# A change to a kernel

A Trainium2 kernel in raw Bass. Each change is traced through the code before it is run; then its result is given, and at the end why.

## The inputs

The reference program's inputs, by name, type and shape:

~~~text
x: float32 [1250, 1024]
src: int32 [20000]
dst: int32 [20000]
edge_weight: float32 [20000]
L0_gnn_wenc: float32 [500, 1024]
L0_gnn_benc: float32 [500]
L0_gnn_wdec: float32 [1024, 500]
L0_gnn_bdec: float32 [1024]
L0_gnn_conv_weight: float32 [500, 500]
L0_gnn_lin_weight: float32 [500, 500]
L0_ffn_rhs: float32 [1024, 1024]
L1_gnn_W1: float32 [1024, 512]
L1_gnn_b1: float32 [512]
L1_gnn_Wg: float32 [4, 1024, 1]
L1_gnn_bg: float32 [4, 1]
L1_ffn_W_r: float32 [1024, 1024]
L1_ffn_W_k: float32 [1024, 1024]
L1_ffn_W_v: float32 [1024, 1024]
L1_ffn_mu_r: float32 [1024]
L1_ffn_mu_k: float32 [1024]
~~~

## The kernel

This version passes the check below. Parts that the changes do not touch are left out, as marked.

~~~python
from contextlib import ExitStack
import concourse.bass as bass
from concourse import mybir
F32 = mybir.dt.float32
BF16 = mybir.dt.bfloat16
F32R = mybir.dt.float32r
I32 = mybir.dt.int32
I16 = mybir.dt.int16
ALU = mybir.AluOpType
ACT = mybir.ActivationFunctionType
AX = mybir.AxisListType
N, D, E = 1250, 1024, 20000
TN = 125
NT = N // TN
CH = E // TN
EMB = 500
MB = EMB // TN
KD = D // 128
H = 512
STEPS = 4
W = 22
NWIN = -(-N // W)
PADN = 1275
HALF = 512
MAGIC = float(3 << 22)
EPS = 1e-5
COLS = [(0, 418), (418, 416), (834, 416)]
RING = 5
PARTS = 3 * NT
SLOTS = 4
DENSE = 3 * MB * KD + NT * MB
EARLY = 4
LN_AT = {t: 4 + 4 * (t - EARLY) for t in range(EARLY, NT)}
UNROLLED = 28
STAGED = 5
GROUPS = [(0, 4), (4, 4), (8, 2)]
HALVES = 2
HT = NT // HALVES
HN = HT * TN
BLOCKS = 3 * KD
HP = HN + 1
HGROUPS = [(0, 314), (314, 312)]
REAL = [(0, 314), (314, 311)]
OPERAND = [0, 1, 1, 0]
MIX_AT = {5: (0, 1, 2, 3), 6: (4, 5, 6), 7: (7,)}
STORES = [(0, 4), (4, 6), (6, 8)]
ARENA = 52360
SPLIT = 35744
def group_end(n):
    return KD * min(n + 1, 12) + MB * max(n + 1 - 12, 0)
def tiles_for(n):
    return -(-n // TN)
def build(nc, x, src, dst, edge_w, wenc_t, benc, wdec_t, bdec, conv, lin_t, rhs, W1, b1, Wg, bg,
          W_ffn, mu_r, mu_k, out):
    with ExitStack() as ctx:
        def sem(name):
            return ctx.enter_context(nc.semaphore(name))
        def sb(name, shape, dt=F32):
            return ctx.enter_context(nc.sbuf_tensor(name, shape, dt))
# ... lines 60 to 62 left out
        def own(name, off, shape, dt=F32R):
            return nc.alloc_sbuf_tensor_at(name, shape, dt, offset=arena_base + 4 * off)
        def aligned(off):
            return -(-off // 8) * 8
        def at(off, n, rows=TN):
            if off + n <= SPLIT:
                return arena_low[0:rows, off:off + n]
            return arena_high[0:rows, off - SPLIT:off - SPLIT + n]
        def tiles(off, a, b, rows=TN):
            return at(off, a * b, rows).rearrange("p (a b) -> p a b", b=b)
        edges = tiles(0, 2 * NT, PADN)
        counts = edges[:, NT:2 * NT, :]
        X = tiles(0, NT, D)
        o_tail = NT * D
        assert PADN >= N + W
        raw2 = [at(o_tail + b * D, D, 128) for b in range(2)]
        xT = tiles(o_tail, KD, TN, 128)
        o_a = aligned(2 * NT * PADN)
        xlnT = tiles(o_a, KD, N, 128)
        h2 = tiles(o_a, NT, EMB)
        qT = at(o_a, NT * KD * TN // 2, 128).bitcast(BF16).rearrange("p (t k n) -> p t k n", t=NT, k=KD)
        counts16 = at(NT * PADN, NT * N // 2).bitcast(I16).rearrange("p (s n) -> p s n", n=N)
        x_staged = tiles(NT * PADN + NT * N // 2, STAGED, D)
        assert NT * PADN + NT * N // 2 + STAGED * D <= o_a
        g_lo = own("g_lo", NT * PADN + NT * N // 2, [128, NT, H])
        g_hi = own("g_hi", o_a, [128, NT, H])
        o_b = aligned(o_a + NT * H)
        houtT = tiles(o_b, MB, N)
        state = own("state", o_b, [128, NT, H], F32)[0:TN]
        o_c = aligned(o_b + NT * H)
        assert o_c == SPLIT
        wenc = tiles(o_c, KD, EMB, 128)
        wdec = tiles(o_c, MB, D)
        w1 = tiles(o_c, KD, H, 128)
        m_scratch = own("m_scratch", o_c, [128, RING, 4 * TN], F32)
        o_hi = aligned(o_c + RING * 4 * TN)
        o_lo = aligned(o_hi + RING * 4 * TN)
        m_hi = own("m_hi", o_hi, [128, RING, 4 * TN])
        m_lo = own("m_lo", o_lo, [128, RING, 4 * TN])
        diag = tiles(o_lo + RING * 4 * TN, NT, TN)
        o_d = o_c + KD * H
        hT = tiles(o_d, MB, N)
        qR = at(o_d, KD * D // 2, 128).bitcast(BF16).rearrange("p (k n) -> p k n", k=KD)
        o_e = aligned(o_d + NT * H)
        xin = [at(o_e + b * D, D) for b in range(2)]
        y = [at(o_e + (2 + b) * D, D) for b in range(2)]
        convw = tiles(o_e, MB, EMB)
        linw = tiles(o_e + 2 * D, MB, EMB)
        raw1 = [at(o_e + b * D, D, 128) for b in range(2)]
        qtile = [at(o_e + b * D // 2, D // 2).bitcast(BF16) for b in range(2)]
        b1_row = at(o_e, H)
        tmp = [at(o_e + D + b * H, H) for b in range(2)]
        o_f = aligned(o_e + 4 * D)
        bdec_row = at(o_f, D)
        rs_row = at(o_f + D, D, 128)
        inv_row = at(o_f + 2 * D, D, 128)
        wg_row = [at(o_f + b * D, D) for b in range(2)]
        deg_sum_rows = at(o_f + 2 * D, N)
        first_counts = at(o_f + 2 * D, N // 2).bitcast(I16)
        def columns(i, k=1):
            return at(o_f + i * CH, k * CH)
        e_int = columns(0, 2).bitcast(I32).rearrange("p (a c) -> p a c", a=2)
        e_f = columns(2, 2).rearrange("p (a c) -> p a c", a=2)
        e_w = columns(4)
        w_part = columns(5, 3).rearrange("p (a c) -> p a c", a=3)
        src_lo, s0, s1, s2, key0, key = (columns(8 + i) for i in range(6))
        base_i = columns(14).bitcast(I32)
        extremes = at(o_d, 2 * CH).rearrange("p (a c) -> p a c", a=2)
        reduced = at(o_d + 2 * CH, 2 * CH).rearrange("p (a c) -> p a c", a=2)
        as_bf16 = at(o_d + 4 * CH, CH // 2).bitcast(BF16)
        hot_words = 252 + NT * W // 2
        o_hot = [o_e + 3 * D, o_e + 3 * D + hot_words, o_f + 15 * CH, o_f + 15 * CH + hot_words]
        assert len(o_hot) == SLOTS and 2 * hot_words <= D and o_hot[3] + hot_words <= ARENA
        lo_hot = [at(o, 252).bitcast(BF16).rearrange("p (a s) -> p a s", a=4) for o in o_hot]
        win_hot = [at(o + 252, NT * W // 2).bitcast(BF16) for o in o_hot]
        w_raw = [own(f"w_raw{b}", o_tail + b * D, [128, D], F32) for b in range(2)]
        o_xop = [aligned(o_tail + 2 * D), o_a]
        x_hi = [own(f"x_hi{b}", o_xop[b], [128, KD, HP]) for b in range(2)]
        x_lo = [own(f"x_lo{b}", aligned(o_xop[b] + KD * HP), [128, KD, HP]) for b in range(2)]
        o_mixed = aligned(o_xop[0] + 2 * KD * HP)
        mixed = [at(o_mixed + b * HP, HP, 128) for b in range(2)]
        o_w = [aligned(NT * PADN + NT * N // 2 + NT * H), aligned(o_f + 2 * D + 2 * HN - D)]
        w_hi = [own(f"w_hi{b}", aligned(o_e + 2 * D) + b * D, [128, D]) for b in range(2)]
        w_lo = [own(f"w_lo{b}", o_w[b], [128, D]) for b in range(2)]
        xl = tiles(o_c, KD, HN + 1, 128)
        gates = tiles(o_c + KD * (HN + 1), KD, HN, 128)
        o_mixt = o_c + KD * (2 * HN + 1)
        mixt = [at(o_mixt + b * HN, HN, 128) for b in range(2)]
        yl = [at(o_f + b * D, D) for b in range(2)]
        turn_banks = [(6, 7), (0, 1)]
        def place(c):
            return c % 2 if c < HT else 0
        prod = [at(o_f + D + b * HN, HN, 128) for b in range(2)]
        assert o_mixed + 2 * HP <= o_w[0] and o_w[0] + D <= o_a
        assert o_xop[1] + 2 * KD * HP <= SPLIT and o_mixt + 2 * HN <= o_e + 2 * D
        assert aligned(o_e + 2 * D) + 2 * D <= o_f and o_w[1] + D <= ARENA
        ident = sb("ident", [128, 128])
        identb = sb("identb", [128, 128], BF16)
        ones = sb("ones", [128, 128])
        iota = sb("iota", [128, NT * W], BF16)
        win_start = sb("win_start", [128, NWIN])
        st = sb("st", [128, 12])
        mv = sb("mv", [128, 2])
        std = sb("std", [128, 1])
        rstd = sb("rstd", [128, 1])
        eps = sb("eps", [128, 1])
        flag = sb("flag", [128, 4])
        npass_i = sb("npass_i", [128, 1], I32)
        benc_c = sb("benc_c", [128, MB])
        deg_c = sb("deg_c", [128, NT])
        dis_c = sb("dis_c", [128, NT])
        amax = sb("amax", [128, 1])
        lscale = sb("lscale", [128, NT])
        linv = sb("linv", [128, NT])
        magic = sb("magic", [128, 2])
        dot_a = sb("dot_a", [128, NT])
        dot_b = sb("dot_b", [128, NT])
        bias_b = sb("bias_b", [128, STEPS * NT])
        bg_row = sb("bg_row", [128, STEPS])
        mu = sb("mu", [128, 4, KD])
        ps = ctx.enter_context(nc.psum_tensor("ps", [128, 8, HALF], F32))
        def bank(i, n=HALF, rows=TN, o=0):
            return ps[0:rows, i, o:o + n]
        def tile_of(a, t):
            return a[:, bass.ds(t, 1), :].rearrange("p a d -> p (a d)")
        ld_edges, ld_enc, ld_conv, ld_lin, ld_dec = (sem("ld_edges"), sem("ld_enc"), sem("ld_conv"),
                                                       sem("ld_lin"), sem("ld_dec"))
# ... lines 190 to 213 left out
        bias_set, diag_set, a_row, tanh_out = sem("bias_set"), sem("diag_set"), sem("a_row"), sem("tanh_out")
        m_set, hi_set, lo_set, g_hi_set, g_lo_set = (sem("m_set"), sem("hi_set"), sem("lo_set"), sem("g_hi_set"),
                                                     sem("g_lo_set"))
        slot_free, g_mm, g_out, x3_ready = sem("slot_free"), sem("g_mm"), sem("g_out"), sem("x3_ready")
        mu_set, part_mix, mix_set, x_hi_set, x_lo_set = (sem("mu_set"), sem("part_mix"), sem("mix_set"),
                                                         sem("x_hi_set"), sem("x_lo_set"))
        half_turned, half_copied, col_set = sem("half_turned"), sem("half_copied"), sem("col_set")
        zero_col = sem("zero_col")
        w_hi_set, w_lo_set, block_mm = sem("w_hi_set"), sem("w_lo_set"), sem("block_mm")
# ... lines 223 to 230 left out
        NG = 12 + NT + 12
        NM = STEPS * PARTS
# ... lines 233 to 283 left out
            def load_weights(half, first):
                with sp.Fori(first, BLOCKS - 1, 2) as i:
                    for b in range(2):
                        sp.wait_ge(w_lo_set, half * BLOCKS + i + b - 1)
                        sp.dma_start(w_raw[b][:], W_ffn[bass.ds(i + b, 1)].rearrange("a p m -> p (a m)")
                                     ).then_inc(ld_block[b], 16)
            def store(half, d0, d1):
                sp.wait_ge(y_out, 2 * (half * KD + d1))
                nodes, columns = slice(half * HT, (half + 1) * HT), slice(d0 * 128, d1 * 128)
                sp.dma_start(out_t[:, nodes, columns], X[:, nodes, columns]).then_inc(stored, 16)
# ... lines 294 to 300 left out
        def _(pool):
# ... lines 302 to 353 left out
            def low_part(k, p):
                m = slice(0, part_list[p][2] * TN)
                pool.wait_ge(hi_set, k * PARTS + p + 1)
                pool.tensor_tensor(m_lo[0:TN, p % RING, m], m_scratch[0:TN, p % RING, m],
                                   m_hi[0:TN, p % RING, m].bitcast(F32), ALU.subtract).then_inc(lo_set, 1)
            def low_weights(i, b):
                pool.wait_ge(w_hi_set, i + 1)
                pool.tensor_tensor(w_lo[b][:], w_raw[b][:], w_hi[b][:].bitcast(F32), ALU.subtract).then_inc(w_lo_set, 1)
            def add_state(t):
                pool.wait_ge(g_out, (STEPS - 1) * NT + t + 1)
                pool.tensor_tensor(X[:, t, H:D], X[:, t, H:D], state[:, t, :], ALU.add).then_inc(x3_ready, 1)
            with pool.Fori(0, STEPS - 1) as k:
# ... lines 366 to 379 left out
        def _(dve):
            def variance(xt, n):
                dve.bn_stats(st[0:TN, 0:6], xt[:, 0:HALF]).then_inc(ln_step, 1)
                dve.bn_stats(st[0:TN, 6:12], xt[:, HALF:D]).then_inc(ln_step, 1)
                dve.wait_ge(ln_step, n * 3 + 2)
                dve.bn_aggr(mv[0:TN, :], st[0:TN, :]).then_inc(ln_var, 1)
            def inverse_deviation(n):
                dve.wait_ge(ln_std, n + 1)
                dve.reciprocal(rstd[0:TN, :], std[0:TN, :]).then_inc(ln_step, 1)
                dve.wait_ge(ln_step, n * 3 + 3)
            def stats(xt, n):
                variance(xt, n)
                inverse_deviation(n)
            def normalise(dst_ap, xt):
                dve.tensor_scalar(dst_ap, xt, mv[0:TN, 0:1], rstd[0:TN, :],
                                  ALU.subtract, ALU.mult).then_inc(ln_out, 1)
            dve.wait_ge(consts, 10)
            count = [0]
            def then(ins):
                count[0] += 1
                ins.then_inc(prep, 1)
                dve.wait_ge(prep, count[0])
# ... lines 402 to 436 left out
            def hots(c, b):
                dve.tensor_scalar(lo_hot[b][:, 3, 0:TN], iota[0:TN, 0:TN], src_lo[:, bass.ds(c, 1)], None,
                                  ALU.is_equal).then_inc(plain_ready, 1)
                dve.tensor_scalar(win_hot[b], iota[0:TN, :], key[:, bass.ds(c, 1)], None,
                                  ALU.is_equal).then_inc(hot_ready, 1)
            start_regs = [dve.alloc_register(f"start{b}") for b in range(SLOTS)]
            def windows_of(c, n):
                dve.reg_load(start_regs[0:n], base_i[0:1, bass.ds(c, n)])
                return [dve.snap(r, min_val=0, max_val=N - 1) for r in start_regs[0:n]]
            def add_chunk(start, b, i, first=False):
                dve.wait_ge(chunk_sum, i + 1)
                if not first:
                    dve.wait_ge(chunk_added, i)
                window = edges[:, :, bass.ds(start, W)]
                dve.tensor_tensor(window, bank(4 + b, 2 * NT * W).rearrange("p (a w) -> p a w", w=W),
                                  window, ALU.add).then_inc(chunk_added, 1)
            def set_window(j):
                in_pass = [0]
                def step(ins):
                    in_pass[0] += 1
                    ins.then_inc(window_set, 1)
                    dve.wait_ge(window_set, j * 9 + in_pass[0])
# ... lines 459 to 468 left out
            def first_chunks(j):
                for c in range(SLOTS):
                    hots(c, c)
                add_chunk(windows_of(0, 1)[0], 0, j * CH, first=True)
            def other_chunks(j, c0):
                with dve.Fori(c0, CH - SLOTS + 1, SLOTS) as c:
                    starts = windows_of(c - SLOTS + 1, SLOTS)
                    for b in range(SLOTS):
                        hots(c + b, b)
                        add_chunk(starts[b], (b + 1) % SLOTS, j * CH + c + b - SLOTS + 1)
                starts = windows_of(CH - SLOTS + 1, SLOTS - 1)
                for c in range(CH - SLOTS + 1, CH):
                    add_chunk(starts[c - (CH - SLOTS + 1)], c % SLOTS, j * CH + c)
                dve.wait_ge(chunk_added, j * CH + CH)
# ... lines 483 to 513 left out
            dve.wait_ge(deg_sum, 1)
            dve.tensor_scalar(deg_c[0:TN, :], bank(4, NT), 1.0, None, ALU.max).then_inc(deg_col, 1)
            dve.wait_ge(deg_root, 1)
            dve.reciprocal(dis_c[0:TN, :], deg_c[0:TN, :]).then_inc(dis_set, 1)
# ... lines 518 to 528 left out
            for t in range(NT):
                xt = X[:, t, :]
                dve.wait_ge(xb_ready, t + 1)
                for h in range(2):
                    dve.wait_ge(dec_mm, 2 * t + h + 1)
                    col = slice(h * HALF, (h + 1) * HALF)
                    xb = x_staged[:, t, col] if t < STAGED else xt[:, col]
                    dve.tensor_tensor(xt[:, col], bank(2 * (t % 2) + h), xb, ALU.add).then_inc(dec_out, 1)
                dve.wait_ge(dec_out, 2 * t + 2)
# ... lines 538 to 549 left out
            def dot_products(gt, k, t):
                for i, (dot, junk) in enumerate(((dot_a, tmp[0]), (dot_b, tmp[1]))):
                    dve.tensor_tensor_reduce(junk, gt, wg_row[k % 2][:, i * H:(i + 1) * H], 1.0, 0.0,
                                             ALU.mult, ALU.add, dot[0:TN, t:t + 1]).then_inc(dots, 1)
# ... lines 554 to 572 left out
            def graph_input(t):
                if t == 0:
                    dve.wait_ge(ld_wg[0], 16)
                    dve.wait_ge(ld_b1, 16)
                dve.wait_ge(g0_mm, t + 1)
                dve.tensor_tensor(state[:, t, :], bank(4), b1_row, ALU.add).then_inc(g0_out, 1)
                dve.wait_ge(g0_out, t + 1)
                dve.wait_ge(x2_ready, 2 * min(t + 3, NT))
                dve.wait_ge(dots, 2 * t)
                dot_products(state[:, t, :], 0, t)
# ... lines 583 to 589 left out
            def bias_and_diag(k, t0, cnt):
                dve.wait_ge(dots, 2 * (NT * k + t0 + cnt))
                dve.tensor_scalar(bias_b[0:TN, k * NT + t0:k * NT + t0 + cnt], dot_b[0:TN, t0:t0 + cnt], bg_row[0:TN, k:k + 1], None,
                                  ALU.add).then_inc(bias_set, 1)
                for t in range(t0, t0 + cnt):
                    dve.tensor_scalar(diag[:, t, :], ident[0:TN, 0:TN], dot_a[0:TN, t:t + 1], None,
                                      ALU.mult).then_inc(diag_set, 1)
            def matrix_part(k, p):
                g, t0, cnt, s = part_list[p]
                dve.wait_ge(tanh_out, k * PARTS + p + 1)
                m = m_scratch[0:TN, p % RING, 0:cnt * TN]
                dve.tensor_tensor(m, m, counts16[:, s, t0 * TN:(t0 + cnt) * TN], ALU.mult).then_inc(m_set, 1)
            def low_state(k, t):
                dve.wait_ge(g_hi_set, k * NT + t + 1)
                dve.scalar_tensor_tensor(g_lo[0:TN, t, :], state[:, t, :], dis_c[0:TN, t:t + 1],
                                         g_hi[0:TN, t, :].bitcast(F32), ALU.mult, ALU.subtract).then_inc(g_lo_set, 1)
            def new_state(k, g):
                t0, cnt = GROUPS[g]
                if k == 0 and g == 0:
                    dve.wait_ge(g0_added, NT)
                for t in range(t0, t0 + cnt):
                    if t < t0 + cnt - 1:
                        dve.wait_ge(g_mm, k * (NT - len(GROUPS)) + t - g + 1)
                    else:
                        dve.wait_ge(slot_free, k * PARTS + (g + 1) * NT)
                    dve.scalar_tensor_tensor(state[:, t, :], bank(t % 5), dis_c[0:TN, t:t + 1], state[:, t, :],
                                             ALU.mult, ALU.add).then_inc(g_out, 1)
            def next_inputs(k, g):
                t0, cnt = GROUPS[g]
                if k + 1 < STEPS:
                    dve.wait_ge(ld_wg[(k + 1) % 2], 16 * ((k + 1) // 2 + 1))
                    for t in range(t0, t0 + cnt):
                        dve.wait_ge(g_out, k * NT + t + 1)
                        dve.wait_ge(dots, 2 * ((k + 1) * NT + t))
                        dot_products(state[:, t, :], k + 1, t)
                    bias_and_diag(k + 1, t0, cnt)
            dve.wait_ge(ld_small, 48)
            for t0, cnt in GROUPS:
                bias_and_diag(0, t0, cnt)
            for k in range(STEPS):
                for p in range(PARTS):
                    if p < NT:
                        low_state(k, p)
                    matrix_part(k, p)
                    if p == RING - 1 and k:
                        new_state(k - 1, 2)
                        next_inputs(k - 1, 2)
                    if p == NT + RING - 1:
                        new_state(k, 0)
                        next_inputs(k, 0)
                    if p == 2 * NT + RING - 1:
                        new_state(k, 1)
                next_inputs(k, 1)
            dve.tensor_scalar(mu[:, 2:4, :], mu[:, 0:2, :], -1.0, 1.0, ALU.mult, ALU.add).then_inc(mu_set, 1)
            def last_norm(c):
                dve.wait_ge(x3_ready, c + 1)
                stats(X[:, c, :], c + 3 * NT)
                before = c - 1 if c < HT else c
                if before > 0:
                    dve.wait_ge(half_turned, 2 * before)
                normalise(yl[place(c)], X[:, c, :])
            def mix(m):
                which, k = m // KD % 2, m % KD
                dve.wait_ge(part_mix, m + 1)
                if m >= 2:
                    dve.wait_ge(x_lo_set, m - 1)
                dve.scalar_tensor_tensor(mixed[m % 2][:, 0:HN], xl[:, k, 1:HN + 1], mu[:, which, k:k + 1], mixt[m % 2],
                                         ALU.mult, ALU.add).then_inc(mix_set, 1)
            def low_mix(m):
                k, b = m % KD, OPERAND[m // KD]
                dve.wait_ge(x_hi_set, m + 1)
                dve.tensor_tensor(x_lo[b][:, k, :], mixed[m % 2], x_hi[b][:, k, :].bitcast(F32),
                                  ALU.subtract).then_inc(x_lo_set, 1)
            def low_act(j):
                d, (c0, cn), b = j // 2 % KD, HGROUPS[j % 2], j // (2 * KD)
                dve.wait_ge(act_hi_set, j + 1)
                dve.tensor_tensor(x_lo[b][:, d, c0:c0 + cn], mixed[j % 2][:, 0:cn],
                                  x_hi[b][:, d, c0:c0 + cn].bitcast(F32), ALU.subtract).then_inc(act_lo_set, 1)
            def add_back(n):
                half, d = divmod(n, KD)
                dve.wait_ge(turned_back, n + 1)
                col = slice(d * 128, (d + 1) * 128)
                for t0, cnt, b in ((0, 4, 4), (4, HT - 4, 5)):
                    xt = X[:, half * HT + t0:half * HT + t0 + cnt, col]
                    dve.tensor_tensor(xt, xt, bank(b, cnt * 128).rearrange("p (t f) -> p t f", t=cnt),
                                      ALU.add).then_inc(y_out, 1)
            for c in range(HT):
                last_norm(c)
                if c == 0:
                    new_state(STEPS - 1, 2)
            dve.wait_ge(slot_free, NM)
            dve.wait_ge(lo_set, NM)
            dve.memset(xl[:, :, 0:1], 0.0).then_inc(col_set, 1)
            for b in range(2):
                dve.memset(mixed[b][:, HN:HP], 0.0).then_inc(zero_col, 1)
            for m in range(KD):
                mix(m)
                if m:
                    low_mix(m - 1)
            low_mix(KD - 1)
            for half in range(HALVES):
                base = half * BLOCKS
                for d in range(KD):
                    m = (2 * half + 1) * KD + d
                    mix(m)
                    low_mix(m)
                    if half and d == 0:
                        add_back(KD - 1)
                first = half * 2 * KD
                for j in range(first, first + 2 * KD):
                    dve.wait_ge(relu_set, j + 1)
                    relu = mixed[j % 2][:, 0:HGROUPS[j % 2][1]]
                    dve.tensor_tensor(relu, relu, relu, ALU.mult).then_inc(act_set, 1)
                    if j > first:
                        low_act(j - 1)
                low_act(first + 2 * KD - 1)
                for d in range(KD):
                    n = half * KD + d
                    if half == 0 and d < HT:
                        last_norm(HT + d)
                    if half == 0:
                        for k in MIX_AT.get(d, ()):
# ... lines 712 to 727 left out
        def _(act):
            def root(n):
                act.wait_ge(ln_var, n + 1)
                act.activation(std[0:TN, :], mv[0:TN, 1:2], ACT.Sqrt, bias=eps[0:TN, :]).then_inc(ln_std, 1)
            act.wait_ge(consts, 10)
            def turned_copy(t, half, b):
                act.wait_ge(turned, 2 * t + half + 1)
                act.activation(xlnT[:, 4 * half:4 * half + 4, t * TN:(t + 1) * TN],
                               bank(b, 4 * TN, 128).rearrange("p (k n) -> p k n", k=4),
                               ACT.Copy).then_inc(turned_out, 1)
            for t in range(EARLY):
                root(t)
                for half in range(2):
                    turned_copy(t, half, 2 * (t % 2) + half)
            def weigh(c, b, i):
                act.wait_ge(plain_ready, i + 1)
                for p in range(2):
                    last = act.activation(lo_hot[b][:, p, 0:TN], lo_hot[b][:, 3, 0:TN], ACT.Copy,
                                          scale=w_part[:, p, bass.ds(c, 1)])
                last.then_inc(part01_ready, 1)
            def group_out(n):
                act.wait_ge(mm, n + 1)
                if n < 12:
                    c0, cn = COLS[n // MB]
                    m = n % MB
                    act.activation(hT[:, m, c0:c0 + cn], bank(n % 3, cn), ACT.Sigmoid,
                                   bias=benc_c[0:TN, m:m + 1]).then_inc(mm_out, 1)
                else:
                    act.activation(h2[:, n - 12, :], bank(n % 3, EMB), ACT.Copy).then_inc(mm_out, 1)
            act.wait_ge(ld_enc, 32)
            n = 0
            for c in range(CH):
                weigh(c, c % SLOTS, c)
                for t, at_chunk in LN_AT.items():
                    if c == at_chunk:
                        root(t)
                    for half in range(2):
                        if c == at_chunk + 3 + half:
                            turned_copy(t, half, 3)
                while n < 12 + NT and group_end(n) * CH <= (c - 2) * DENSE:
                    group_out(n)
                    n += 1
# ... lines 770 to 791 left out
            def round_tile(t):
                b = t % 2
                act.wait_ge(q_step, 3 * t + 3)
                act.activation(y[b], y[b], ACT.Identity, bias=magic[0:TN, 0:1],
                               scale=linv[0:TN, t:t + 1]).then_inc(q_rounded, 1)
                act.wait_ge(q_rounded, 2 * t + 1)
                if t >= 2:
                    act.wait_ge(q_turned, t - 1)
                act.activation(qtile[b], y[b], ACT.Identity, bias=magic[0:TN, 1:2]).then_inc(q_rounded, 1)
            def round_rhs(k):
                act.wait_ge(rmul, k + 1)
                act.activation(raw2[k % 2], raw2[k % 2], ACT.Identity, bias=magic[:, 0:1]).then_inc(rround, 1)
                act.wait_ge(rround, k + 1)
                act.activation(qR[:, k, :], raw2[k % 2], ACT.Identity, bias=magic[:, 1:2]).then_inc(rq, 1)
            def q_copy(t):
                act.wait_ge(q_turned, t + 1)
                turned_q = ps[:, 4, :].bitcast(BF16)[:, 0:KD * 126].rearrange("p (k n) -> p k n", k=KD)
                act.activation(qT[:, t, :, :], turned_q[:, :, 0:TN], ACT.Copy).then_inc(q_copied, 1)
            root(NT)
            for t in range(NT):
                round_tile(t)
                if t + 1 < NT:
                    root(t + NT + 1)
                if t < KD:
                    round_rhs(t)
                q_copy(t)
            def x_copy(t, first=False):
                for half in range(2):
                    if not first:
                        act.wait_ge(g0_mm, t)
                    act.wait_ge(turned, 2 * NT + 2 * t + half + 1)
                    act.activation(xT[:, 4 * half:4 * half + 4, :],
                                   bank(2 + half, 4 * TN, 128).rearrange("p (k n) -> p k n", k=4),
                                   ACT.Copy).then_inc(turned_out, 1)
            act.wait_ge(rq, KD)
            root(2 * NT)
            root(2 * NT + 1)
            x_copy(0, first=True)
            with act.Fori(1, NT - 1) as t:
                root(t + 2 * NT + 1)
                x_copy(t)
            x_copy(NT - 1)
            def high_weights(i):
                if i >= 2:
                    act.wait_ge(block_mm, 2 * (i - 1))
                act.wait_ge(ld_block[i % 2], 16 * (i // 2 + 1))
                act.activation(w_hi[i % 2][:], w_raw[i % 2][:], ACT.Copy).then_inc(w_hi_set, 1)
            def high_part(k, p, first):
                m = slice(0, part_list[p][2] * TN)
                if p >= RING or not first:
                    act.wait_ge(slot_free, k * PARTS + p - RING + 1)
                act.wait_ge(m_set, k * PARTS + p + 1)
                act.activation(m_hi[0:TN, p % RING, m], m_scratch[0:TN, p % RING, m], ACT.Copy).then_inc(hi_set, 1)
            def step(k, first):
                for p, (g, t0, cnt, s) in enumerate(part_list):
                    if g == 0:
                        if not first:
                            act.wait_ge(g_out, k * NT + s - NT + 1)
                            act.wait_ge(slot_free, k * PARTS + s - NT + 1)
                        act.activation(g_hi[0:TN, s, :], state[:, s, :], ACT.Copy,
                                       scale=dis_c[0:TN, s:s + 1]).then_inc(g_hi_set, 1)
                        for i, (first_source, _) in enumerate(GROUPS):
                            if s == first_source:
                                act.wait_ge(bias_set, k * len(GROUPS) + i + 1)
                    if s == 0:
                        act.wait_ge(a_row, k * len(GROUPS) + g + 1)
                    if p >= RING or not first:
                        act.wait_ge(lo_set, k * PARTS + p - RING + 1)
                    act.activation(m_scratch[0:TN, p % RING, 0:cnt * TN], bank(5 + g, cnt * TN), ACT.Tanh,
                                   bias=bias_b[0:TN, k * NT + s:k * NT + s + 1]).then_inc(tanh_out, 1)
                    if p:
                        high_part(k, p - 1, first)
                high_part(k, PARTS - 1, first)
            act.wait_ge(g0_out, NT)
            for k in range(STEPS):
                step(k, k == 0)
                if k == 0:
                    for b in range(2):
                        high_weights(b)
            def half_copy(c):
                j = c % HT
                for i in range(2):
                    act.wait_ge(half_turned, 2 * c + i + 1)
                    act.activation(xl[:, 4 * i:4 * i + 4, 1 + j * TN:1 + (j + 1) * TN],
                                   bank(turn_banks[place(c)][i], 4 * TN, 128).rearrange("p (k n) -> p k n", k=4),
                                   ACT.Copy).then_inc(half_copied, 1)
            def mix_term(m):
                which, k = m // KD % 2, m % KD
                if m >= 2:
                    act.wait_ge(mix_set, m - 1)
                act.activation(mixt[m % 2], xl[:, k, 0:HN], ACT.Copy,
                               scale=mu[:, 2 + which, k:k + 1]).then_inc(part_mix, 1)
            def high_mix(m):
                k, b = m % KD, OPERAND[m // KD]
                act.wait_ge(mix_set, m + 1)
                act.activation(x_hi[b][:, k, :], mixed[m % 2], ACT.Copy).then_inc(x_hi_set, 1)
            root(3 * NT)
            act.wait_ge(slot_free, NM)
            act.wait_ge(lo_set, NM)
            for c in range(HT):
                if c + 1 < HT:
                    root(3 * NT + c + 1)
                half_copy(c)
            act.wait_ge(mu_set, 1)
            act.wait_ge(zero_col, 2)
            act.wait_ge(col_set, 1)
            act.wait_ge(half_copied, 2 * HT)
            for m in range(KD):
                mix_term(m)
                if m:
                    high_mix(m - 1)
            high_mix(KD - 1)
            for half in range(HALVES):
                base = half * BLOCKS
                for d in range(KD):
                    if base + d:
                        high_weights(base + d + 1)
                    mix_term((2 * half + 1) * KD + d)
                    if d == 0:
                        if half == 0:
                            act.wait_ge(x3_ready, NT)
                        else:
                            act.wait_ge(block_mm, 2 * BLOCKS)
                    high_mix((2 * half + 1) * KD + d)
                    for g, (c0, cn) in enumerate(REAL):
                        act.wait_ge(block_mm, 2 * (base + d) + g + 1)
                        act.activation(gates[:, d, c0:c0 + cn], bank(2 * (d % 2) + g, cn, 128),
                                       ACT.Sigmoid).then_inc(gate_set, 1)
                first = half * 2 * KD
                def high_act(j):
                    d, (c0, cn) = j // 2 % KD, HGROUPS[j % 2]
                    act.wait_ge(act_set, j + 1)
                    act.activation(x_hi[half][:, d, c0:c0 + cn], mixed[j % 2][:, 0:cn],
                                   ACT.Copy).then_inc(act_hi_set, 1)
                for j in range(first, first + 2 * KD):
# ... lines 927 to 929 left out
                    if j < first + 2:
                        act.wait_ge(x_lo_set, (2 * half + 2) * KD)
                    else:
                        act.wait_ge(act_lo_set, j - 1)
                    cn = HGROUPS[j % 2][1]
# ... lines 935 to 938 left out
                for d in range(KD):
                    if half == 0 and d < HT:
                        root(3 * NT + HT + d)
                    if base + 2 * KD + d + 1 < HALVES * BLOCKS:
                        high_weights(base + 2 * KD + d + 1)
                    if half == 0:
                        if d == 0:
                            act.wait_ge(mix_set, 2 * KD)
                            act.activation(xl[:, :, 0], xl[:, :, HN], ACT.Copy).then_inc(col_set, 1)
                            act.wait_ge(col_set, 2)
                        if d < HT:
                            half_copy(HT + d)
                        for k in MIX_AT.get(d, ()):
                            if k == 0:
                                act.wait_ge(half_copied, 4 * HT)
                            mix_term(2 * KD + k)
                            high_mix(2 * KD + k)
        @block.tensor
        def _(pe):
            def turn(tile, banks, done):
                for half in range(2):
                    for k in range(4):
                        f = 4 * half + k
                        t = pe.transpose(bank(banks[half], TN, 128, k * TN), tile[:, f * 128:(f + 1) * 128],
                                         ident[0:TN, 0:TN])
                    t.then_inc(done, 1)
            pe.wait_ge(consts, 10)
            for t in range(EARLY):
                b = t % 2
                pe.wait_ge(ln_out, t + 1)
                if t >= 2:
                    pe.wait_ge(turned_out, 2 * t - 2)
                turn(y[b], (2 * b, 2 * b + 1), turned)
            def turn_beside(t, half):
                pe.wait_ge(ln_out, t + 1)
                pe.wait_ge(turned_out, 2 * t + half)
                for k in range(4):
                    f = 4 * half + k
                    last = pe.transpose(bank(3, TN, 128, k * TN), y[0][:, f * 128:(f + 1) * 128], ident[0:TN, 0:TN])
                last.then_inc(turned, 1)
            def chunk_product(b, i):
                pe.wait_ge(part01_ready, i + 1)
                pe.wait_ge(part2_ready, i + 1)
                pe.wait_ge(hot_ready, i + 1)
                for p in range(3):
                    pe.matmul(bank(4 + b, NT * W), lo_hot[b][:, p, 0:TN], win_hot[b],
                              start=(p == 0), stop=(p == 2), skip_group_check=True)
                pe.matmul(bank(4 + b, NT * W, TN, NT * W), lo_hot[b][:, 3, 0:TN], win_hot[b],
                          start=False, stop=True, skip_group_check=True).then_inc(chunk_sum, 1)
            def dense_product(i):
                if i < 12 * KD:
# ... lines 990 to 1032 left out
            def degrees():
                pe.wait_ge(deg_rows, NT - 1)
                for t in range(NT):
                    last = pe.matmul(bank(4, 1, TN, t), deg_sum_rows[:, t * TN:(t + 1) * TN], ones[0:TN, 0:1],
                                     start=True, stop=True, skip_group_check=True)
                last.then_inc(deg_sum, 1)
# ... lines 1039 to 1041 left out
            for m in range(MB):
                for i, (c0, cn) in enumerate(COLS):
                    pe.wait_ge(mm_out, n - 3)
                    for s in range(NT):
                        pe.matmul(bank(n % 4, cn), h2[:, s, m * TN:(m + 1) * TN],
                                  edges[:, s, c0:c0 + cn], start=(s == 0), stop=False)
                    if n == 12 + NT:
                        pe.wait_ge(ld_lin, 16)
                    for k in range(MB):
                        last = pe.matmul(bank(n % 4, cn), linw[:, k, m * TN:(m + 1) * TN], hT[:, k, c0:c0 + cn],
                                         start=False, stop=(k == MB - 1))
                    last.then_inc(mm, 1)
                    n += 1
                    if (m, i) == (1, 0):
                        degrees()
            def turn_q(t):
                pe.wait_ge(q_rounded, 2 * t + 2)
                if t:
                    pe.wait_ge(q_copied, t)
                for f in range(KD):
                    last = pe.transpose(ps[:, 4, :].bitcast(BF16)[:, f * 126:f * 126 + TN],
                                        qtile[t % 2][:, f * 128:(f + 1) * 128], identb[0:TN, 0:TN])
                last.then_inc(q_turned, 1)
# ... lines 1065 to 1076 left out
            def integer_product(t):
                pe.wait_ge(q_copied, t + 1)
                pe.wait_ge(int_scaled, 2 * t)
                for h in range(2):
                    for k in range(KD):
                        lhs = qT[:, bass.ds(t, 1), k, :].rearrange("p t n -> p (t n)")
                        last = pe.matmul(bank(h), lhs, qR[:, k, h * HALF:(h + 1) * HALF],
                                         start=(k == 0), stop=(k == KD - 1))
                    last.then_inc(int_mm, 1)
            def graph_input(t, first=False):
                pe.wait_ge(turned_out, 2 * NT + 2 * t + 2)
                if not first:
                    pe.wait_ge(g0_out, t)
                for k in range(KD):
                    last = pe.matmul(bank(4), xT[:, k, :], w1[:, k, :], start=(k == 0), stop=(k == KD - 1))
                last.then_inc(g0_mm, 1)
            def turn_x(t):
                pe.wait_ge(ln_out, 2 * NT + t + 1)
                pe.wait_ge(turned_out, 2 * NT + 2 * t)
                turn(y[1], (2, 3), turned)
            pe.wait_ge(rq, KD)
            pe.wait_ge(dec_out, 2 * (NT - 1))
            integer_product(0)
            turn_q(NT - 1)
            pe.wait_ge(dec_out, 2 * NT)
            integer_product(1)
            turn_x(0)
            pe.wait_ge(ld_w1, 16)
            integer_product(2)
            graph_input(0, first=True)
            turn_x(1)
            with pe.Fori(3, NT) as t:
                integer_product(t)
                graph_input(t - 2)
                turn_x(t - 1)
            graph_input(NT - 2)
            turn_x(NT - 1)
            graph_input(NT - 1)
            def target_row(k, g, first):
                t0, cnt = GROUPS[g]
                pe.wait_ge(diag_set, k * NT + t0 + cnt)
                if not first:
                    pe.wait_ge(tanh_out, (k - 1) * PARTS + (g + 1) * NT)
                for d in range(cnt):
                    last = pe.matmul(bank(5 + g, TN, TN, d * TN), ones[0:TN, 0:TN], diag[:, t0 + d, :],
                                     start=True, stop=True, skip_group_check=True)
                last.then_inc(a_row, 1)
            def group_sums(k, g, first):
                t0, cnt = GROUPS[g]
                for s in range(NT):
                    slot = (g * NT + s) % RING
                    pe.wait_ge(lo_set, k * PARTS + g * NT + s + 1)
                    if g == 0:
                        pe.wait_ge(g_lo_set, k * NT + s + 1)
                    for d in range(cnt):
                        t = t0 + d
                        if s == 0 and (t >= 5 or not first):
                            pe.wait_ge(g_out, k * NT + t - 4)
                        m = slice(d * TN, (d + 1) * TN)
                        for i, (lhs, rhs_s) in enumerate(((m_hi, g_hi), (m_hi, g_lo), (m_lo, g_hi))):
                            last = pe.matmul(bank(t % 5), lhs[0:TN, slot, m], rhs_s[0:TN, s, :],
                                             start=(s == 0 and i == 0), stop=(s == NT - 1 and i == 2))
                        if s == NT - 1 and d < cnt - 1:
                            last.then_inc(g_mm, 1)
                    last.then_inc(slot_free, 1)
            pe.wait_ge(g0_out, NT)
            for g in range(len(GROUPS)):
                target_row(0, g, True)
            group_sums(0, 0, True)
            group_sums(0, 1, True)
            with pe.Fori(1, STEPS) as k:
                target_row(k, 0, False)
                group_sums(k - 1, 2, False)
                target_row(k, 1, False)
                group_sums(k, 0, False)
                target_row(k, 2, False)
                group_sums(k, 1, False)
            group_sums(STEPS - 1, 2, False)
            def turn_half(c):
                pe.wait_ge(ln_out, c + 3 * NT + 1)
                before = c - 1 if c < HT else c
                if before > 0:
                    pe.wait_ge(half_copied, 2 * before)
                turn(yl[place(c)], turn_banks[place(c)], half_turned)
            def block(i, b, operand, bank_free, ready):
                pe.wait_ge(w_lo_set, i + 1)
                for g, (c0, cn) in enumerate(HGROUPS):
                    pe.wait_ge(*bank_free(g))
                    for k in range(KD):
                        if ready:
                            pe.wait_ge(*ready(k, g))
                        w = slice(k * 128, (k + 1) * 128)
                        for j, (lhs, rhs_s) in enumerate(((w_hi, x_hi), (w_hi, x_lo), (w_lo, x_hi))):
                            last = pe.matmul(bank(2 * b + g, cn, 128), lhs[b][:, w],
                                             rhs_s[operand][:, k, c0:c0 + cn],
                                             start=(k == 0 and j == 0), stop=(k == KD - 1 and j == 2))
                    last.then_inc(block_mm, 1)
            def blocks(base, operand, out, count, before, ready, between=None):
                for d in range(2):
                    block(base + d, d, operand, lambda g: before(d, g), ready if d == 0 else None)
                    if d == 0 and between is not None:
                        turn_back(between)
                with pe.Fori(2, KD - 1, 2) as d:
                    for b in range(2):
                        block(base + d + b, b, operand, lambda g: (out, count + 2 * (d + b - 2) + g + 1), None)
            def turn_back(n):
                pe.wait_ge(prod_set, 2 * n + 2)
                if n:
                    pe.wait_ge(y_out, 2 * n)
                for t in range(HT):
                    last = pe.transpose(bank(4 + t // 4, 128, TN, (t % 4) * 128),
                                        prod[n % 2][:, t * TN:(t + 1) * TN], ident[:, :])
                last.then_inc(turned_back, 1)
            pe.wait_ge(tanh_out, NM)
            pe.wait_ge(g_out, STEPS * NT - 2)
            for c in range(HT):
                turn_half(c)
            for half in range(HALVES):
                base, count = half * BLOCKS, half * 2 * KD
                def banks_before(d, g):
                    if half == 0:
                        return g_out, STEPS * NT
                    return prod_set, count - 3 + 2 * d + g
                blocks(base, half, gate_set, count, banks_before,
                       lambda k, g: (x_lo_set, half * 2 * KD + k + 1), KD - 1 if half else None)
                blocks(base + KD, 1 - half, relu_set, count, lambda d, g: (gate_set, count + 2 * (KD - 2 + d) + g + 1),
                       lambda k, g: (x_lo_set, (half * 2 + 1) * KD + k + 1))
                for d in range(KD):
                    def value_banks(g):
                        if d < 2:
                            return relu_set, count + 2 * (KD - 2 + d) + g + 1
                        return prod_set, count + 2 * (d - 2) + g + 1
                    block(base + 2 * KD + d, d % 2, half, value_banks,
                          (lambda k, g: (act_lo_set, count + 2 * k + g + 1)) if d == 0 else None)
                    if d:
                        turn_back(half * KD + d - 1)
                    if half == 0 and d < HT:
                        turn_half(HT + d)
            turn_back(HALVES * KD - 1)
def kernel(x, src, dst, edge_weight, L0_gnn_wenc, L0_gnn_benc, L0_gnn_wdec, L0_gnn_bdec, L0_gnn_conv_weight,
# ... lines 1217 to 1221 left out
    def chunks(a):
        return np.asarray(a).reshape(CH, TN).T
    def blocks(a, p):
        return np.asarray(a).reshape(-1, p).T
    def output_blocks(w):
        return np.asarray(w).reshape(KD, 128, KD, 128).transpose(0, 3, 2, 1).reshape(KD, 128, D)
    arrays = {
        "x": x, "src": chunks(src), "dst": chunks(dst), "edge_w": chunks(edge_weight),
        "wenc_t": np.asarray(L0_gnn_wenc).T, "benc": blocks(L0_gnn_benc, TN),
        "wdec_t": np.asarray(L0_gnn_wdec).T, "bdec": L0_gnn_bdec,
        "conv": L0_gnn_conv_weight, "lin_t": np.asarray(L0_gnn_lin_weight).T, "rhs": L0_ffn_rhs,
        "W1": L1_gnn_W1, "b1": L1_gnn_b1, "Wg": np.asarray(L1_gnn_Wg).reshape(STEPS, 2 * H),
        "bg": np.asarray(L1_gnn_bg).reshape(STEPS),
        "W_ffn": np.concatenate([output_blocks(w) for w in (L1_ffn_W_r, L1_ffn_W_k, L1_ffn_W_v)]),
        "mu_r": blocks(L1_ffn_mu_r, 128), "mu_k": blocks(L1_ffn_mu_k, 128),
    }
    arrays = {k: np.ascontiguousarray(v) for k, v in arrays.items()}
    nc = bacc.Bacc("TRN2", target_bir_lowering=False, num_devices=1)
    args = {k: nc.dram_tensor(f"in_{k}", v.shape, mybir.dt.from_np(v.dtype), kind="ExternalInput").ap()
            for k, v in arrays.items()}
    args["out"] = nc.dram_tensor("out_x", (N, D), F32, kind="ExternalOutput").ap()
    build(nc, **args)
    got = run_bass_kernel_spmd(nc, [{f"in_{k}": v for k, v in arrays.items()}], core_ids=[0])
    return got.results[0]["out_x"]
~~~

## The check

Each version is built for the chip and then run in the instruction-level simulator with its race detector on. The run must end, and the outputs must be finite and agree with the reference within bounds. A version can fail by a data race, a semaphore race, a deadlock, NaN or inf, wrong values, a read of memory that it has not written, or a refusal by the build. The simulator fills memory that was never written with NaN and refuses most reads of bytes that still belong to an earlier tile.

## Change 1, to the kernel above

~~~diff
--- before.py
+++ after.py
@@ -148,10 +148,13 @@
         gates = tiles(o_c + KD * (HN + 1), KD, HN, 128)
         o_mixt = o_c + KD * (2 * HN + 1)
         mixt = [at(o_mixt + b * HN, HN, 128) for b in range(2)]
-        yl = [at(o_f + b * D, D) for b in range(2)]
-        turn_banks = [(6, 7), (0, 1)]
+        yl = [at(o_f, D), at(o_f + D, D)] + [at(NT * PADN + i * D, D) for i in range(HT - 2)]
+        turn_banks = [(6, 7), (0, 1), (2, 5)]
+        assert (HT - 2) * D <= NT * N // 2
         def place(c):
-            return c % 2 if c < HT else 0
+            return c if c < HT else 0
+        def banks_of(c):
+            return turn_banks[place(c) % 3]
         prod = [at(o_f + D + b * HN, HN, 128) for b in range(2)]
         assert o_mixed + 2 * HP <= o_w[0] and o_w[0] + D <= o_a
         assert o_xop[1] + 2 * KD * HP <= SPLIT and o_mixt + 2 * HN <= o_e + 2 * D
@@ -631,22 +634,22 @@
                     if p < NT:
                         low_state(k, p)
                     matrix_part(k, p)
-                    if p == RING - 1 and k:
+                    if p == 1 and k:
+                        next_inputs(k - 1, 1)
                         new_state(k - 1, 2)
+                    if p == 6 and k:
                         next_inputs(k - 1, 2)
                     if p == NT + RING - 1:
                         new_state(k, 0)
                         next_inputs(k, 0)
                     if p == 2 * NT + RING - 1:
                         new_state(k, 1)
-                next_inputs(k, 1)
             dve.tensor_scalar(mu[:, 2:4, :], mu[:, 0:2, :], -1.0, 1.0, ALU.mult, ALU.add).then_inc(mu_set, 1)
             def last_norm(c):
                 dve.wait_ge(x3_ready, c + 1)
                 stats(X[:, c, :], c + 3 * NT)
-                before = c - 1 if c < HT else c
-                if before > 0:
-                    dve.wait_ge(half_turned, 2 * before)
+                if c >= HT:
+                    dve.wait_ge(half_turned, 2 * c)
                 normalise(yl[place(c)], X[:, c, :])
             def mix(m):
                 which, k = m // KD % 2, m % KD
@@ -673,10 +676,10 @@
                     xt = X[:, half * HT + t0:half * HT + t0 + cnt, col]
                     dve.tensor_tensor(xt, xt, bank(b, cnt * 128).rearrange("p (t f) -> p t f", t=cnt),
                                       ALU.add).then_inc(y_out, 1)
+            dve.wait_ge(m_set, NM)
             for c in range(HT):
                 last_norm(c)
-                if c == 0:
-                    new_state(STEPS - 1, 2)
+            new_state(STEPS - 1, 2)
             dve.wait_ge(slot_free, NM)
             dve.wait_ge(lo_set, NM)
             dve.memset(xl[:, :, 0:1], 0.0).then_inc(col_set, 1)
@@ -873,7 +876,7 @@
                 for i in range(2):
                     act.wait_ge(half_turned, 2 * c + i + 1)
                     act.activation(xl[:, 4 * i:4 * i + 4, 1 + j * TN:1 + (j + 1) * TN],
-                                   bank(turn_banks[place(c)][i], 4 * TN, 128).rearrange("p (k n) -> p k n", k=4),
+                                   bank(banks_of(c)[i], 4 * TN, 128).rearrange("p (k n) -> p k n", k=4),
                                    ACT.Copy).then_inc(half_copied, 1)
             def mix_term(m):
                 which, k = m // KD % 2, m % KD
@@ -885,12 +888,11 @@
                 k, b = m % KD, OPERAND[m // KD]
                 act.wait_ge(mix_set, m + 1)
                 act.activation(x_hi[b][:, k, :], mixed[m % 2], ACT.Copy).then_inc(x_hi_set, 1)
-            root(3 * NT)
+            for c in range(HT):
+                root(3 * NT + c)
             act.wait_ge(slot_free, NM)
             act.wait_ge(lo_set, NM)
             for c in range(HT):
-                if c + 1 < HT:
-                    root(3 * NT + c + 1)
                 half_copy(c)
             act.wait_ge(mu_set, 1)
             act.wait_ge(zero_col, 2)
@@ -1147,17 +1149,16 @@
             with pe.Fori(1, STEPS) as k:
                 target_row(k, 0, False)
                 group_sums(k - 1, 2, False)
+                group_sums(k, 0, False)
                 target_row(k, 1, False)
-                group_sums(k, 0, False)
                 target_row(k, 2, False)
                 group_sums(k, 1, False)
             group_sums(STEPS - 1, 2, False)
             def turn_half(c):
                 pe.wait_ge(ln_out, c + 3 * NT + 1)
-                before = c - 1 if c < HT else c
-                if before > 0:
-                    pe.wait_ge(half_copied, 2 * before)
-                turn(yl[place(c)], turn_banks[place(c)], half_turned)
+                if c >= 3:
+                    pe.wait_ge(half_copied, 2 * (c - 2 if c < HT else c))
+                turn(yl[place(c)], banks_of(c), half_turned)
             def block(i, b, operand, bank_free, ready):
                 pe.wait_ge(w_lo_set, i + 1)
                 for g, (c0, cn) in enumerate(HGROUPS):
~~~

### Trace

**Step 1. The diff by hunk.**
- Layout: `yl` grows to HT = 5 buffers. Two stay at o_f and three sit at NT*PADN + i*D, over `counts16`. `turn_banks` gains (2, 5); `place(c)` becomes c for c < 5; `banks_of` is new.
- DVE step loop: `next_inputs(k, 1)` moves from the end of step k to p == 1 of step k+1. `new_state(k - 1, 2)` moves from p == 4 to p == 1, and `next_inputs(k - 1, 2)` from p == 4 to p == 6. Semaphores: g_out, dots, bias_set, diag_set.
- `last_norm`: the half_turned wait remains only for c >= HT.
- DVE tail: a new wait on m_set NM, and `new_state(STEPS - 1, 2)` now follows all five norms.
- ACT: `half_copy` reads `banks_of(c)`; the five `root` calls come before the slot_free/lo_set waits.
- PE loop: `group_sums(k, 0)` moves ahead of `target_row(k, 1)`.
- PE `turn_half`: the half_copied wait starts at c = 3, with c - 2.

**Step 2. Layout sums.** NT*PADN = 12750. The extra buffers occupy 12750 to 15822, inside the `counts16` words 12750 to 19000. 3*1024 = 3072 <= 6250, so the new assert holds, and all of it lies below SPLIT = 35744, so `at` takes one arena. Are the `counts16` bytes still needed when `last_norm(2)` writes them? Their printed step reader is `matrix_part`, on DVE; `dve.wait_ge(m_set, NM)` with NM = 120 means every such read has completed. That line closes it.

**Step 3. DVE, step k = 1, p = 0 and 1.** Earlier in step 0, `next_inputs(0, 0)` at p = 14 raised dots to 2*(10 + 4) = 28 and diag_set to 14. At p = 1, `next_inputs(0, 1)` waits g_out 5..8, already met by `new_state(0, 1)` at p = 24 of step 0, and dots 28, 30, 32, 34 in turn. It sets bias_set to 5 and diag_set to 18. Could diag tiles 4..7 still be under read by `target_row(0, 1)`? DVE passed `matrix_part(0, 10)`, whose tanh_out came after ACT waited on that row's a_row, so that read is finished.

**Step 4. `new_state(0, 2)` at p = 1.** It needs g_mm 7 and slot_free 30, so `group_sums(0, 2)` must finish. PE reaches it after `target_row(1, 0)`, which needs diag_set 14 and tanh_out 10; both hold. Its part 29 needs lo_set 30, which needs `high_part(0, 29)`. ACT issues that at the end of step 0, before anything of step 1. No cycle here; g_out becomes 10.

**Step 5. `next_inputs(0, 2)` at p = 6.** `matrix_part(1, 6)` needs tanh_out 37. ACT reaches tanh for p = 6 after bias_set 5 (s = 4), available from p = 1. Before it comes `high_part(1, 4)`, which needs slot_free 30. Then `next_inputs(0, 2)` sets bias_set 6 and diag_set 20. ACT needs bias_set 6 only at s = 8. `high_part(1, 5)` needs slot_free 31, that is, `group_sums(1, 0)` at s = 0; its largest bank wait, t = 3, is g_out 10 + 3 - 4 = 9, already met. Progress continues to p = 9.

**Step 6. The PE reorder against ACT at p = 10.** PE now runs `target_row(k, 0)`, `group_sums(k - 1, 2)`, `group_sums(k, 0)`, `target_row(k, 1)`. Parts are group-major: `group_sums` uses slot (g * NT + s) % RING and lo_set k * PARTS + g * NT + s + 1. So p = 10 is g = 1, s = 0.

In ACT `step(1)` at p = 10, `if s == 0:` makes it `act.wait_ge(a_row, k * len(GROUPS) + g + 1)`, which is 3 + 1 + 1 = 5. Rows issued so far: three before the Fori, one from `target_row(1, 0)`, so a_row = 4. The fifth comes from `target_row(1, 1)`.

Can PE get there? It must first pass `group_sums(1, 0)`, whose last source, s = 9, waits `lo_set` >= 30 + 0 + 9 + 1 = 40.

Who raises lo_set to 40? `low_part(1, 9)` on the pool, after `pool.wait_ge(hi_set, k * PARTS + p + 1)` = 40. hi_set 40 comes from `high_part(1, 9)`.

Where does ACT issue that? The loop body ends with `if p: high_part(k, p - 1, first)`, so `high_part(1, 9)` stands after the a_row wait and the tanh of p = 10.

**Step 7. Is there another way out?** After p = 9 ACT has issued `high_part` through 8, so hi_set = 39 and lo_set = 39 at most. The loop carrying `low_part` on the pool is partly left out, but `low_part` itself cannot pass hi_set 40. hi_set is incremented only in `high_part`, and a_row only in `target_row`, in the printed lines. PE executes its queue in order, so `target_row(1, 1)` cannot overtake the lo_set wait.

The cycle is ACT (a_row 5) → PE (lo_set 40) → pool (hi_set 40) → ACT. DVE then stops at `matrix_part(1, 10)`, waiting tanh_out 41. The old order put `target_row(k, 1)` before `group_sums(k, 0)`, which supplied a_row 5 in time. By contrast `target_row(k, 2)` still precedes `group_sums(k, 1)`, so p = 20 would have its row. Step 0 is unaffected, since all three rows are issued before any sums.

**Step 8. The tail, briefly.** `turn_half` in banks (2, 5) at c = 2 would follow tanh_out NM and g_out 38, both waited on by PE. Yet `new_state(3, 2)` reads banks 8 % 5 = 3 and 9 % 5 = 4, and neither is in (6, 7), (0, 1) or (2, 5). For c = 3 and 4, half_copied 2 and 4 release the reused banks. ACT's five `root` calls wait only ln_var, which DVE produces without a wait on ACT's copies. No conflict shows, and none of this is reached.

**Step 9. Forecast.** The wait cycle at step k = 1, part 10 does not depend on timing, and it precedes all the changed tail code. The earlier changed accesses, in steps 3 to 5, are ordered. The expected first failure is a deadlock between ACT, PE and the pool.

Verdict before the run: it deadlocks (chance of passing: 2 in 100).

### Result

The version deadlocked.

~~~text
DeadlockException: Deadlock detected!
simulate(): machine quiescent with 15 timeline(s) still parked — deadlock:
  Core 0: ACT waits for PE, PE waits for PL, PL waits for ACT.
  The program has branches, so an instruction said to be still to come may never run.
  Core 0: ACT is stuck at I-4239 (EventSemaphore, just before kernel.py:863): a_row (Sem171) is 4 and must be >= 5. PE I-7830 (Matmult, 
~~~

## Trying a fix

Step 6 found this wait cycle. ACT's a_row 4 against 5 in the message is its wait at k = 1, p = 10: the missing fifth row is `target_row(1, 1)`, queued behind `group_sums(1, 0)`. PE waits for PL, and PL for ACT, as steps 6 and 7 trace; the PE line is cut.

~~~diff
--- before.py
+++ after.py
@@ -1150,6 +1150,6 @@
                 target_row(k, 0, False)
                 group_sums(k - 1, 2, False)
+                target_row(k, 1, False)
                 group_sums(k, 0, False)
-                target_row(k, 1, False)
                 target_row(k, 2, False)
                 group_sums(k, 1, False)
~~~

Row 1 now needs diag_set 18 and tanh_out 20 at k = 1. DVE raises the first at p = 1, before its wait on `group_sums(0, 2)`, and the second is past, so a_row 5 comes before any wait on lo_set 40. The later p = 6 inputs feed only row 2. The risk is the unreached tail: `yl` overlaps `x_hi[0]`, but half_copied 10 orders those writes. Left-out pool and SP waits remain unseen. Chance of passing: 87 in 100.

The patched version passed the check.

The run confirms that the restored order ends the deadlock and passes the check; the patched version was not run on a chip. The patch cures the fault. It gives up the change's start of `group_sums(k, 0)` ahead of row 1. In ACT, issuing `high_part(k, 9)` before the `a_row` wait of p = 10 would also break this wait cycle (not run). The forecast's "feed only row 2" is false: they also raise `bias_set` 6, ACT's wait at s = 8.

## Why change 1 failed

A queue executed in order may not wait for work that its own later instruction must release. This rule comes from the code: PE runs the rows and the sums in one queue. Before the change, issuing the row ahead of the first group's sums protected these lines. A chip would hang too (not run); the Trainium skill's page on debugging hangs lists unsatisfiable semaphore waits as a cause.

The trace in hindsight. Steps 6 and 7 decided it, and both hold. The message confirms ACT's wait and the three engines; the counts of PE and Pool in those steps follow from the code. Step 7 noted that the pool loop is partly left out; the printed wait in `low_part` suffices, and the message agrees. The later pass settles, for the checker, the moved DVE calls of steps 3 to 5 and the tail of step 8, which stand unaltered in the patched version. The trace named no second fault, and the run showed none.

To carry over. When a producer is moved behind a loop of waits on the same engine queue, check whether any wait in the loop depends, directly or through other engines, on the very increment that was moved. Here it was the last `lo_set` wait, through a `high_part` that ACT issues one part late.
